# A change to a kernel

A Trainium2 kernel in Tile for eight cores. Each change is traced through the code before it is run; then its result is given, and at the end why.

## The inputs

From the reference program:

~~~python
kernel_name = 'mk_adaln_d1_jaxref_r8_9aa6c8'
~~~

The reference program's inputs, by name, type and shape, before any split over the cores:

~~~text
L0_attn_u: bfloat16 [4, 512, 256]
L0_attn_W_in: bfloat16 [4640, 256]
L0_attn_conv_w: bfloat16 [4352, 1, 4]
L0_attn_conv_b: bfloat16 [4352]
L0_attn_z_bias: bfloat16 [256]
L0_attn_D: bfloat16 [32]
L0_attn_W_out: bfloat16 [256, 256]
L0_ffn_W1: bfloat16 [1024, 256]
L0_ffn_W2: bfloat16 [256, 1024]
L0_ffn_W3: bfloat16 [1024, 256]
L0_c: bfloat16 [4, 256]
L0_wmod: bfloat16 [256, 1536]
~~~

## The kernel

This version passes the check below.

~~~python
import contextlib
import numpy as np
import ml_dtypes
from concourse import mybir
import concourse.bass as bass
from concourse.libnrt import (
    TRN2_NUM_CORES_PER_NODE,
    PhysicalAddress,
    get_dma_mask_from_physical,
    logical_to_physical_core_id,
)
AF = mybir.ActivationFunctionType
ALU = mybir.AluOpType
BF = mybir.dt.bfloat16
F32 = mybir.dt.float32
NODE = TRN2_NUM_CORES_PER_NODE
GROUP = [list(range(8))]
EPS = 1e-5
C_IDENT, C_DM, C_TM, C_PAD1, C_END1 = 0, 128, 160, 224, 256
C_U, C_TRI, C_O, C_ONE, C_BLK, C_END2 = 0, 128, 256, 384, 512, 528
def _constants():
    p = np.arange(128)
    k, m = p[:, None], p[None, :]
    same = (k // 64) == (m // 64)
    a = np.zeros((128, C_END1), np.float32)
    a[:, C_IDENT:C_DM] = k == m
    a[:, C_DM:C_TM] = (k % 32) == np.arange(32)[None, :]
    a[:, C_TM:C_PAD1] = (k % 64) <= np.arange(64)[None, :]
    b = np.zeros((128, C_END2), np.float32)
    b[:, C_U:C_TRI] = same & (k > m)
    b[:, C_TRI:C_O] = same & (k <= m)
    b[:, C_O:C_ONE] = same
    b[:, C_ONE:C_BLK] = 1.0
    b[:, C_BLK:C_END2] = (k // 64) == (np.arange(16)[None, :] // 8)
    h = np.array([[1.0]])
    while h.shape[0] < 128:
        h = np.block([[h, h], [h, -h]])
    h8 = h[:8, :8]
    h8k = np.einsum("ij,dc->idjc", h8, np.eye(32)).reshape(2, 128, 256).transpose(1, 0, 2).reshape(128, 512)
    return [t.astype(ml_dtypes.bfloat16) for t in (a, b, h, h8k)]
def _ranks(node_id_4):
    phys = [logical_to_physical_core_id(lg, node_id_4, trn_type="TRN2") for lg in range(NODE)]
    return {phys[lg]: (lg, phys) for lg in range(NODE)}
def _spread(mask, start, n):
    es = [e for e in range(16) if mask >> e & 1]
    return sum(1 << es[(start + i) % len(es)] for i in range(n))
def input_shard_spec():
    batch = ("core_a", "core_b")
    every = ("core_a", "core_b", "hbm")
    return {
        "L0_attn_u": (batch, None, None),
        "L0_c": (batch, None),
        "L0_attn_z_bias": ("hbm",),
        "L0_attn_D": ("hbm",),
        "L0_ffn_W1": (every, None),
        "L0_ffn_W3": (every, None),
        "L0_ffn_W2": (every, None),
    }
def kernel(tc, ins, outs):
    ET = mybir.EngineType
    with (
        tc.sbuf_pool(name="sb", bufs=1) as sb,
        tc.psum_pool(name="pa", bufs=2) as pa,
        tc.psum_pool(name="pb", bufs=4) as pb,
        tc.psum_pool(name="pc", bufs=2) as pc,
    ):
        with tc.manual_schedule(engines={ET.PE, ET.Activation, ET.DVE, ET.Pool}):
            with contextlib.ExitStack() as stack:
                _body(tc, ins, outs, sb, pa, pb, pc, stack)
def _body(tc, ins, outs, sb, pa, pb, pc, stack):
    nc = tc.nc
    V, S, G, PE = nc.vector, nc.scalar, nc.gpsimd, nc.tensor
    u = ins["L0_attn_u"]
    W = ins["L0_attn_W_in"]
    k1d, k2d, khd, k8d = [nc.inline_tensor(t, name=f"kc{i}") for i, t in enumerate(_constants())]
    def T(shape, dt, name):
        return sb.tile(shape, dt, name=name)
    def PA():
        return pa.tile([128, 512], F32, name="pa_t", tag="pa_t")
    def PB():
        return pb.tile([128, 512], F32, name="pb_t", tag="pb_t")
    def PC():
        return pc.tile([128, 512], F32, name="pc_t", tag="pc_t")
    def PCb():
        return pc.tile([128, 1024], BF, name="pc_t", tag="pc_t")
    def PBb():
        return pb.tile([128, 1024], BF, name="pb_t", tag="pb_t")
    def PAb():
        return pa.tile([128, 1024], BF, name="pa_t", tag="pa_t")
    K1 = T([128, C_END1], BF, "K1")
    K2 = T([128, C_END2], BF, "K2")
    HAD = T([128, 128], BF, "HAD")
    K8 = T([128, 2, 256], BF, "K8")
    x_t = T([128, 4, 256], BF, "x_t")
    crow = T([2, 128], BF, "crow")
    wm = T([128, 2, 1536], BF, "wm")
    WB = T([128, 8, 256], BF, "WB")
    WC = T([128, 8, 256], BF, "WC")
    Wx = T([128, 256], BF, "Wx")
    Wz = T([128, 256], BF, "Wz")
    WA = T([16, 256], BF, "WA")
    cw = T([9, 2, 512], BF, "cw")
    cb = T([17, 128], BF, "cb")
    zb = T([1, 128], BF, "zb")
    Db = T([128, 16], BF, "Db")
    W1 = T([128, 256], BF, "W1")
    W3 = T([128, 256], BF, "W3")
    W2 = T([128, 2, 128], BF, "W2")
    WO = T([128, 2, 256], BF, "WO")
    xo = T([128, 2, 256], BF, "xo")
    wmv = ins["L0_wmod"][:, :].rearrange("(k p) n -> p k n", p=128)
    cwd = ins["L0_attn_conv_w"]
    cbd = ins["L0_attn_conv_b"]
    D = nc.sync.dma_start
    E = nc.gpsimd.dma_start
    xv = u[0].rearrange("(t p) d -> p t d", p=128)
    E(out=K1[:], in_=k1d[:, :])
    D(out=x_t[:, 0:2], in_=xv[:, 0:2])
    S.dma_start(out=crow[:], in_=ins["L0_c"][:, :].rearrange("o (k p) -> (o k) p", p=128))
    S.dma_start(out=x_t[:, 2:4], in_=xv[:, 2:4])
    S.dma_start(out=wm[:, :, 0:512], in_=wmv[:, :, 0:512])
    S.preload_act_table_set("natural_log_exp_and_others")
    hs = nc.sync.partition_id() % 2
    hg = nc.gpsimd.partition_id() % 2
    def wrows(off, n):
        return W[bass.ds(hs * n + off, n), :]
    wbv = W[bass.ds(hs * 1024 + 256, 1024), :].rearrange("(n p) d -> p n d", p=128)
    wcv = W[bass.ds(hs * 1024 + 2304, 1024), :].rearrange("(n p) d -> p n d", p=128)
    D(out=WB[:, 0:4], in_=wbv[:, 0:4])
    D(out=WA[:], in_=wrows(4608, 16))
    D(out=WB[:, 4:8], in_=wbv[:, 4:8])
    for src in range(2):
        E(
            out=cw[src * 4:src * 4 + 4].rearrange("j g (i q) -> j (g i) q", i=4),
            in_=cwd[bass.ds(hg * 1024 + 256 + 2048 * src, 1024), :, :].rearrange("(a j r) o k -> j a (r o k)", a=8, j=4),
        )
    E(out=cw[8:9, 0, :], in_=cwd[bass.ds(hg * 128, 128), :, :].rearrange("(a r) o k -> a (r o k)", a=1))
    E(out=cb[16:17, :], in_=cbd[bass.ds(hg * 128, 128)].rearrange("(a q) -> a q", a=1))
    for src in range(2):
        E(
            out=cb[src * 8:src * 8 + 8, :],
            in_=cbd[bass.ds(hg * 1024 + 256 + 2048 * src, 1024)].rearrange("(t q) -> t q", q=128),
        )
    D(out=Wx[:], in_=wrows(0, 128))
    D(out=K2[:], in_=k2d[:, :])
    D(out=WC[:], in_=wcv)
    D(out=W1[:], in_=ins["L0_ffn_W1"][:, :])
    D(out=W3[:], in_=ins["L0_ffn_W3"][:, :])
    w2v = ins["L0_ffn_W2"][:, :].rearrange("d (a i p) -> a i d p", a=2, p=128)
    for a in range(2):
        D(out=W2[:, a], in_=w2v[a])
    D(out=K8[:].rearrange("p a b -> p (a b)"), in_=k8d[:, :])
    D(out=HAD[:], in_=khd[:, :])
    D(out=Wz[:], in_=wrows(4352, 128))
    E(out=zb[:], in_=ins["L0_attn_z_bias"][:].rearrange("(a q) -> a q", a=1))
    E(out=Db[:], in_=ins["L0_attn_D"][:].partition_broadcast(128))
    D(out=wm[:, :, 512:1536], in_=wmv[:, :, 512:1536])
    D(out=WO[:], in_=ins["L0_attn_W_out"][:, :].rearrange("(k p) c -> p k c", p=128))
    D(
        out=xo[:],
        in_=u[0].rearrange("(q h p) d -> h p q d", q=2, h=2)[bass.ds(hs, 1)].rearrange("h p q d -> p (h q) d"),
    )
    ident = K1[:, C_IDENT:C_DM]
    DM = K1[:, C_DM:C_TM]
    TM = K1[:, C_TM:C_PAD1]
    Um = K2[:, C_U:C_TRI]
    TRIm = K2[:, C_TRI:C_O]
    OBD = K2[:, C_O:C_ONE]
    ONE = K2[:, C_ONE:C_BLK]
    BLK = K2[:, C_BLK:C_END2]
    P = T([128, 17, 520], BF, "P")
    XC = T([128, 17, 512], BF, "XC")
    og = [[T([128, 2, 2, 256], BF, f"og{q}{f}") for f in range(2)] for q in range(2)]
    wrm = T([128, 512], BF, "wrm")
    nhalf = T([128, 4], F32, "nhalf")
    epsb = T([128, 1], F32, "epsb")
    V.memset(wrm[:], 0.0)
    V.memset(epsb[:], EPS)
    G.memset(nhalf[:], -0.5)
    G.memset(P[:, :, 0:3], 0.0)
    xb = T([128, 4, 8, 2, 16], BF, "xb")
    G.memset(xb[:].rearrange("p t i r c -> p (t i r c)").bitcast(F32), 0.0)
    def warm(n, alloc, tile_=None):
        w = tile_ or alloc()
        for _ in range(n):
            PE.matmul(w[:], lhsT=wrm[:, 0:128], rhs=wrm[:], start=True, stop=True)
    warm(9, PC)
    sc = T([128, 2], BF, "sc")
    scb = T([128, 2, 128], BF, "scb")
    modv = T([128, 8], F32, "modv")
    gac = T([128, 6], F32, "gac")
    zbp = T([1, 128], BF, "zbp")
    zbf = T([128, 1], F32, "zbf")
    def modvec(half):
        mvp = PC()
        for vi in range(2):
            for dc in range(2):
                col = vi * 2 + dc
                v0 = half * 768 + vi * 256 + dc * 128
                for k in range(2):
                    PE.matmul(
                        mvp[:, col:col + 1], lhsT=wm[:, k, v0:v0 + 128], rhs=sc[:, k:k + 1],
                        start=(k == 0), stop=(k == 1),
                    )
        if half:
            for dc in range(2):
                for k in range(2):
                    PE.matmul(
                        mvp[:, 4 + dc:5 + dc], lhsT=wm[:, k, 512 + dc * 128:640 + dc * 128], rhs=sc[:, k:k + 1],
                        start=(k == 0), stop=(k == 1),
                    )
            PE.matmul(mvp[:, 8:9], lhsT=zbp[:], rhs=ONE[0:1, 0:1], start=True, stop=True)
            V.tensor_copy(zbf[:], mvp[:, 8:9])
            V.tensor_scalar(gac[:, 0:2], in0=mvp[:, 4:6], scalar1=0.0, scalar2=2.0, op0=ALU.is_ge, op1=ALU.mult)
            S.activation(gac[:, 2:4], mvp[:, 4:6], AF.Abs)
            V.tensor_scalar(gac[:, 2:4], in0=gac[:, 2:4], scalar1=0.25, scalar2=None, op0=ALU.max)
        c0 = half * 4
        V.tensor_copy(modv[:, c0:c0 + 2], mvp[:, 0:2])
        V.tensor_scalar(modv[:, c0 + 2:c0 + 4], in0=mvp[:, 2:4], scalar1=1.0, scalar2=None, op0=ALU.add)
        if half:
            V.scalar_tensor_tensor(
                gac[:, 4:6], in0=gac[:, 0:2], scalar=1.0, in1=gac[:, 2:4], op0=ALU.subtract, op1=ALU.mult
            )
    WTx = T([128, 2, 128], BF, "WTx")
    WTz = T([128, 2, 128], BF, "WTz")
    WTA = T([128, 2, 16], BF, "WTA")
    WTB = T([128, 2, 1024], BF, "WTB")
    WTC = T([128, 2, 1024], BF, "WTC")
    def small_T(dst, src, n, eng="v", alloc=None):
        tp = (alloc or PCb)()
        for k in range(2):
            PE.transpose(tp[:, k * n:k * n + n], src[:n, k * 128:k * 128 + 128], ident[:n, :n])
        o = dst[:].rearrange("p k n -> p (k n)")
        if eng == "v":
            V.tensor_copy(o, tp[:, :2 * n])
        else:
            S.copy(o, tp[:, :2 * n])
    def big_T(dst, src, g, eng, alloc=None):
        for k in range(2):
            tp = (alloc[k] if isinstance(alloc, tuple) else alloc or PCb)()
            for i in range(4):
                PE.transpose(tp[:, i * 128:i * 128 + 128], src[:, g * 4 + i, k * 128:k * 128 + 128], ident)
            o = dst[:, k, g * 512:g * 512 + 512].rearrange("p (j i r) -> p i j r", i=4, j=4)
            s_ = tp[:, 0:512].rearrange("p (i j r) -> p i j r", i=4, j=4)
            if eng[k] == "v":
                V.tensor_copy(o, s_)
            else:
                S.copy(o, s_)
    e1 = T([2, 128], F32, "e1")
    sc2 = T([2, 128], BF, "sc2")
    st1 = T([128, 4, 6], F32, "st1")
    mv1 = T([128, 4, 2], F32, "mv1")
    rs1 = T([128, 4], F32, "rs1")
    xh = T([128, 4, 256], BF, "xh")
    hT = T([128, 2, 512], BF, "hT")
    def rstd1(t):
        S.activation(rs1[:, t:t + 2], mv1[:, t:t + 2, 1], AF.Ln, bias=epsb[:])
        S.activation(rs1[:, t:t + 2], rs1[:, t:t + 2], AF.Exp, scale=-0.5)
    def xhat(t):
        V.tensor_scalar(
            xh[:, t, :], in0=x_t[:, t, :], scalar1=mv1[:, t, 0:1], scalar2=rs1[:, t:t + 1],
            op0=ALU.subtract, op1=ALU.mult,
        )
    S.activation(e1[:], crow[:], AF.Exp, scale=-1.0)
    for q in range(2):
        V.memset(og[q][0][:].rearrange("p b r d -> p (b r d)").bitcast(F32), 0.0)
    V.bn_stats(st1[:, 0, :], x_t[:, 0, :])
    V.bn_stats(st1[:, 1, :], x_t[:, 1, :])
    V.tensor_scalar(e1[:], in0=e1[:], scalar1=1.0, scalar2=1e18, op0=ALU.add, op1=ALU.min)
    S.activation(e1[:], e1[:], AF.Ln)
    V.bn_aggr(mv1[:, 0, :], st1[:, 0, :])
    V.bn_aggr(mv1[:, 1, :], st1[:, 1, :])
    rstd1(0)
    S.activation(e1[:], e1[:], AF.Exp, scale=-1.0)
    V.bn_stats(st1[:, 2, :], x_t[:, 2, :])
    V.bn_stats(st1[:, 3, :], x_t[:, 3, :])
    V.bn_aggr(mv1[:, 2, :], st1[:, 2, :])
    V.bn_aggr(mv1[:, 3, :], st1[:, 3, :])
    rstd1(2)
    htp = [PAb(), PAb()]
    def xh_T(t):
        for dc in range(2):
            PE.transpose(htp[dc][:, t * 128:t * 128 + 128], xh[:, t, dc * 128:dc * 128 + 128], ident)
    V.tensor_tensor(sc2[:], in0=e1[:], in1=crow[:], op=ALU.mult)
    tp = PCb()
    PE.transpose(tp[:, 0:2], sc2[:], ident[:2, :2])
    big_T(WTB, WB, 0, "ss", PBb)
    xhat(0)
    xhat(1)
    V.tensor_copy(sc[:], tp[:, 0:2])
    xh_T(0)
    xh_T(1)
    xhat(2)
    xhat(3)
    G.tensor_copy(scb[:], sc[:].unsqueeze(2).to_broadcast([128, 2, 128]))
    modvec(0)
    small_T(WTA, WA, 16)
    xh_T(2)
    xh_T(3)
    V.tensor_scalar(
        hT[:, 0, :], in0=htp[0][:, 0:512], scalar1=modv[:, 2:3], scalar2=modv[:, 0:1], op0=ALU.mult, op1=ALU.add
    )
    S.activation(hT[:, 1, :], htp[1][:, 0:512], AF.Identity, scale=modv[:, 3:4], bias=modv[:, 1:2])
    small_T(WTx, Wx, 128, "s")
    big_T(WTB, WB, 1, "vv", PBb)
    cwT = T([128, 4, 18], BF, "cwT")
    cbT = T([128, 17], F32, "cbT")
    dg = T([128, 4, 16, 32], BF, "dg")
    dgx = T([128, 4, 128], BF, "dgx")
    cwp = PCb()
    for g in range(2):
        n = 9 - g
        for k in range(4):
            c0 = (g * 4 + k) * 10
            PE.transpose(cwp[:, c0:c0 + n], cw[:n, g].rearrange("j (q k) -> j k q", k=4)[:, k], ident[:n, :n])
    for g in range(2):
        V.tensor_copy(
            cwT[:, :, 0:16].rearrange("p k (s g j) -> p k s g j", s=2, g=2)[:, :, :, g, :],
            cwp[:, g * 40:g * 40 + 40].rearrange("p (k c) -> p k c", k=4)[:, :, 0:8].rearrange("p k (s j) -> p k s j", s=2),
        )
    V.tensor_copy(cwT[:, :, 16:17], cwp[:, 0:40].rearrange("p (k c) -> p k c", k=4)[:, :, 8:9])
    def diag(gg, eng):
        eng.tensor_tensor(
            dg[:, :, gg * 4:gg * 4 + 4, :],
            in0=DM.unsqueeze(1).unsqueeze(1).to_broadcast([128, 4, 4, 32]),
            in1=cwT[:, :, gg * 4:gg * 4 + 4].unsqueeze(3).to_broadcast([128, 4, 4, 32]), op=ALU.mult,
        )
    diag(0, V)
    for q in range(2):
        G.memset(og[q][1][:].rearrange("p b r d -> p (b r d)").bitcast(F32), 0.0)
    share = T([128, 768], BF, "share")
    fw = T([128, 8, 768], BF, "fw")
    hin = T([128, 256], BF, "hin")
    def ffn_weights():
        tp = PAb()
        for wi, w_ in enumerate((W1, W3)):
            for k in range(2):
                PE.transpose(tp[:, (wi * 2 + k) * 128:(wi * 2 + k) * 128 + 128], w_[:, k * 128:k * 128 + 128], ident)
        return tp
    def ffn_weights1(tp):
        hp = PB()
        for i in range(2):
            PE.matmul(hp[:, 0:256], lhsT=W2[:, i], rhs=K8[:, i], start=(i == 0), stop=(i == 1))
        V.tensor_copy(hin[:], hp[:, 0:256])
        V.tensor_copy(share[:, 0:512], tp[:, 0:512])
    def ffn_weights2():
        hp = PC()
        PE.matmul(hp[:, 0:256], lhsT=HAD[:], rhs=hin[:], start=True, stop=True)
        V.tensor_scalar(share[:, 512:768], in0=hp[:, 0:256], scalar1=1.0 / 32.0, scalar2=None, op0=ALU.mult)
    yr = [T([128, 2, 128], BF, f"yr{q}") for q in range(2)]
    def ffn_share():
        cc.remote_dma_broadcast_einops(fw[:], share[:], remote_sem=cc.sems[0], repeat="R p f -> S p R f")
        cc.wait_inc(cc.sems[0], 16, acquire=[fw[:]])
    ring = [0]
    def PR():
        ring[0] += 1
        return PA() if ring[0] % 2 else PC()
    def project(slot, lhs, alloc=None):
        ps = (alloc or PR)()
        for k in range(2):
            PE.matmul(ps[:], lhsT=lhs(k), rhs=hT[:, k, :], start=(k == 0), stop=(k == 1))
        if slot in ():
            V.tensor_copy(P[:, slot, 3:515], ps[:])
        else:
            S.copy(P[:, slot, 3:515], ps[:])
    def project_group(gg, js=range(4), alloc=None):
        WT, g = (WTB, gg) if gg < 2 else (WTC, gg - 2)
        for j in js:
            c0 = g * 512 + j * 128
            project(gg * 4 + j, lambda k: WT[:, k, c0:c0 + 128], alloc)
    def bias_evac(s_, src, eng, c=slice(0, 512)):
        if eng == "v":
            V.tensor_scalar(XC[:, s_, c], in0=src[:, c], scalar1=cbT[:, s_:s_ + 1], scalar2=None, op0=ALU.add)
        else:
            S.activation(XC[:, s_, c], src[:, c], AF.Identity, bias=cbT[:, s_:s_ + 1])
    cvb = {}
    def conv_mm(gg):
        cv = cvb[gg] = [PB() for _ in range(4)]
        for k in range(4):
            for i in range(4):
                for j in range(4):
                    PE.matmul(
                        cv[i][32 * j:32 * j + 32, :],
                        lhsT=dg[32 * i:32 * i + 32, k, gg * 4 + j, :],
                        rhs=P[32 * i:32 * i + 32, gg * 4 + j, k:k + 512],
                        start=(k == 0), stop=(k == 3),
                    )
    def conv_group(gg, eng):
        conv_mm(gg)
        for i in range(4):
            bias_evac(gg * 4 + i, cvb[gg][i], eng[i])
    def conv_half(gg, i, half, eng):
        bias_evac(gg * 4 + i, cvb[gg][i], eng, slice(256 * half, 256 * half + 256))
    adt = T([128, 4, 16], BF, "adt")
    ap_ = PC()
    for t in range(4):
        for k in range(2):
            PE.matmul(
                ap_[:, t * 16:t * 16 + 16], lhsT=hT[:, k, t * 128:t * 128 + 128], rhs=WTA[:, k, :],
                start=(k == 0), stop=(k == 1),
            )
    t1 = T([128, 64], F32, "t1")
    t2 = T([128, 64], F32, "t2")
    S.activation(t1[:], ap_[:, 0:64], AF.Abs)
    V.tensor_scalar(t2[:], in0=ap_[:, 0:64], scalar1=0.0, scalar2=None, op0=ALU.max)
    S.activation(t1[:], t1[:], AF.Exp, scale=-1.0)
    S.activation(t1[:], t1[:], AF.Ln, bias=1.0)
    V.scalar_tensor_tensor(
        adt[:].rearrange("p t h -> p (t h)"), in0=t1[:], scalar=-1.0, in1=t2[:], op0=ALU.mult, op1=ALU.subtract
    )
    R = T([128, 4, 16, 64], BF, "R")
    def rtile(t, eng):
        eng.tensor_tensor(
            R[:, t], in0=TM.unsqueeze(1).to_broadcast([128, 16, 64]),
            in1=adt[:, t, :].unsqueeze(2).to_broadcast([128, 16, 64]), op=ALU.mult,
        )
    for t in range(4):
        rtile(t, G)
    cc = stack.enter_context(
        tc.collective(
            replica_groups=GROUP, shared_outs=[fw[:], yr[0][:], yr[1][:]] + [og[q][f][:] for q in range(2) for f in range(2)], sems=7, alternate_barrier_sems=True
        )
    )
    project_group(0)
    cbp = PBb()
    PE.transpose(cbp[:, 0:17], cb[:], ident[:17, :17])
    diag(1, V)
    V.tensor_copy(cbT[:], cbp[:, 0:17])
    diag(2, V)
    V.tensor_tensor(
        dgx[:], in0=ident.unsqueeze(1).to_broadcast([128, 4, 128]),
        in1=cwT[:, :, 16:17].to_broadcast([128, 4, 128]), op=ALU.mult,
    )
    project_group(1, (0, 1))
    conv_group(0, "vvvv")
    project_group(1, (2, 3))
    project(16, lambda k: WTx[:, k, :])
    L = T([128, 8, 512], BF, "L")
    def lidx(g, e, cpp):
        return g * 4 + cpp * 2 + e
    def decay(cpp, g, e, alloc=None):
        sg = (alloc or PR)()
        PE.matmul(
            sg[:], lhsT=Um,
            rhs=R[:, 2 * cpp:2 * cpp + 2, 8 * g:8 * g + 8, :].rearrange("p c (t e) l -> p e c t l", e=2)[:, e],
            start=True, stop=True,
        )
        li = lidx(g, e, cpp)
        S.activation(L[:, li, :], sg[:], AF.Exp)
        G.tensor_tensor(
            L[:, li, :].rearrange("p (s l) -> p s l", l=64),
            in0=L[:, li, :].rearrange("p (s l) -> p s l", l=64),
            in1=TM.unsqueeze(1).to_broadcast([128, 8, 64]), op=ALU.mult,
        )
    dp = PC()
    for i, m_ in enumerate((Um, TRIm)):
        PE.matmul(dp[:, i * 64:i * 64 + 64], lhsT=m_, rhs=adt[:].rearrange("p t h -> p (t h)"), start=True, stop=True)
    av = adt[:].rearrange("p t (i e) -> p e t i", e=2)
    for e in range(2):
        for par in range(2):
            PE.matmul(
                dp[64 * e:64 * e + 64, 128 + 32 * par:160 + 32 * par],
                lhsT=OBD[:, 64 * par:64 * par + 64], rhs=av[:, e], start=True, stop=True,
            )
    dec = T([128, 2, 4, 16], F32, "dec")
    decH = T([128, 2, 4, 8], F32, "decH")
    S.activation(dec[:].rearrange("p a t h -> p (a t h)"), dp[:, 0:128], AF.Exp)
    S.activation(decH[:].rearrange("p r t i -> p (r t i)"), dp[:, 128:192], AF.Exp)
    gs = T([128, 256], F32, "gs")
    gm = T([128, 256], F32, "gm")
    gb = T([128, 256], BF, "gb")
    W2g = T([128, 8, 8, 32], BF, "W2g")
    WoT = T([128, 2, 256], BF, "WoT")
    def gates_mm():
        gp = PC()
        for k in range(2):
            PE.matmul(gp[:, 0:256], lhsT=scb[:, k, :], rhs=wm[:, k, 1280:1536], start=(k == 0), stop=(k == 1))
        return gp
    def gates(gp):
        S.activation(gm[:], gp[:, 0:256], AF.Abs)
        V.tensor_scalar(gs[:], in0=gp[:, 0:256], scalar1=0.0, scalar2=2.0, op0=ALU.is_ge, op1=ALU.mult)
        V.tensor_scalar(gm[:], in0=gm[:], scalar1=0.25, scalar2=None, op0=ALU.max)
        V.scalar_tensor_tensor(gb[:], in0=gs[:], scalar=1.0, in1=gm[:], op0=ALU.subtract, op1=ALU.mult)
    WOp = T([128, 4, 2, 8, 8], BF, "WOp")
    def wo_scale():
        for k in range(2):
            for e in range(2):
                V.tensor_scalar(
                    WOp[:, 2 * k:2 * k + 2, e],
                    in0=WO[:, k].rearrange("p (s i e q) -> p s i e q", s=2, e=2, q=8)[:, :, :, e, :],
                    scalar1=gac[:, 4 + k:5 + k], scalar2=None, op0=ALU.mult,
                )
    def wo_t():
        tp = PAb()
        for s_ in range(2):
            for k in range(2):
                PE.transpose(tp[:, s_ * 256 + k * 128:s_ * 256 + k * 128 + 128], WOp[:, k * 2 + s_].rearrange("p e i q -> p (e i q)"), ident)
        S.copy(WoT[:].rearrange("p s d -> p (s d)"), tp[:, 0:512])
    def w2gate(js):
        for i in js:
            G.tensor_tensor(
                W2g[:, i:i + 2],
                in0=fw[:, :, 512 + i * 32:512 + i * 32 + 64].rearrange("p r (i d) -> p i r d", i=2),
                in1=gb[:].rearrange("p (r d) -> p r d", r=8).unsqueeze(1).to_broadcast([128, 2, 8, 32]),
                op=ALU.mult,
            )
    xtok = T([128, 4, 16, 8], BF, "xtok")
    xd = T([128, 4, 16, 8], BF, "xd")
    xD = T([128, 4, 16, 8], BF, "xD")
    def conv_x():
        cx = PB()
        for k in range(4):
            PE.matmul(cx[:], lhsT=dgx[:, k, :], rhs=P[:, 16, k:k + 512], start=(k == 0), stop=(k == 3))
        bias_evac(16, cx, "v")
    def x_tok():
        tp = PAb()
        for t in range(4):
            PE.transpose(tp[:, t * 128:t * 128 + 128], XC[:, 16, t * 128:t * 128 + 128], ident)
        V.tensor_copy(xtok[:].rearrange("p t h q -> p (t h q)"), tp[:, 0:512])
        V.tensor_tensor(
            xd[:].rearrange("p t h q -> p (t h) q"), in0=xtok[:].rearrange("p t h q -> p (t h) q"),
            in1=dec[:, 0].rearrange("p t h -> p (t h)").unsqueeze(2).to_broadcast([128, 64, 8]), op=ALU.mult,
        )
    def x_blocks():
        for par in range(2):
            q0 = 64 * par
            G.tensor_copy(
                xb[q0:q0 + 64, :, :, par, :].rearrange("p t i c -> p (t i) c"),
                xtok[q0:q0 + 64].rearrange("p t (i e) q -> p (t i) (e q)", e=2),
            )
    def x_skip():
        G.tensor_tensor(
            xD[:], in0=xtok[:],
            in1=Db[:].unsqueeze(1).unsqueeze(3).to_broadcast([128, 4, 16, 8]), op=ALU.mult,
        )
    V.tensor_copy(
        zbp[:].rearrange("p (e i q) -> p e i q", e=2, i=8), zb[:].rearrange("p (i e q) -> p e i q", e=2, q=8)
    )
    decay(0, 0, 0)
    decay(0, 0, 1)
    conv_x()
    big_T(WTC, WC, 0, "ss", PBb)
    modvec(1)
    x_tok()
    decay(1, 0, 0)
    decay(1, 0, 1)
    conv_mm(1)
    tp = PCb()
    for k in range(2):
        PE.transpose(tp[:, k * 128:k * 128 + 128], Wz[:, k * 128:k * 128 + 128], ident)
    for i in range(4):
        bias_evac(4 + i, cvb[1][i], "svsv"[i])
    for e in range(2):
        V.tensor_copy(
            WTz[:, :, 64 * e:64 * e + 64].rearrange("p k (i q) -> p k i q", q=8),
            tp[:, 0:256].rearrange("p (k i e q) -> p k i e q", k=2, e=2, q=8)[:, :, :, e, :],
        )
    decay(0, 1, 0, PC)
    decay(0, 1, 1, PA)
    ftp = ffn_weights()
    wo_scale()
    project_group(2, (0, 1), PB)
    ffn_weights1(ftp)
    project_group(2, (2,), PC)
    big_T(WTC, WC, 1, "vv", PBb)
    Bt = T([128, 4, 1024], BF, "Bt")
    def btok(t, eng, alloc=None):
        tp = (alloc or PBb)()
        for i in range(8):
            PE.transpose(tp[:, i * 128:i * 128 + 128], XC[:, i, t * 128:t * 128 + 128], ident)
        if eng == "v":
            V.tensor_copy(Bt[:, t, :], tp[:])
        else:
            S.copy(Bt[:, t, :], tp[:])
    x_skip()
    x_blocks()
    btok(0, "v")
    project_group(2, (3,), PA)
    btok(1, "v")
    project_group(3, (0,), PC)
    decay(1, 1, 0, PC)
    btok(2, "v")
    project_group(3, (1,), PA)
    decay(1, 1, 1, PA)
    btok(3, "v")
    project_group(3, (2,), PA)
    diag(3, G)
    stb = [PC(), PC()]
    for t in range(4):
        for i in range(8):
            for par in range(2):
                PE.matmul(
                    stb[par][:, t * 128 + i * 16:t * 128 + i * 16 + 16],
                    lhsT=Bt[64 * par:64 * par + 64, t, i * 128:i * 128 + 128],
                    rhs=xd[64 * par:64 * par + 64, t, 2 * i:2 * i + 2, :],
                    start=True, stop=True,
                )
    conv_mm(2)
    project_group(3, (3,), PA)
    S.preload_act_table_set("silu_and_others")
    Sm = T([128, 4, 2, 8, 16], F32, "Sm")
    for par in range(2):
        V.tensor_tensor(
            Sm[:, :, par], in0=stb[par][:].rearrange("p (t i q) -> p t i q", t=4, i=8),
            in1=BLK.unsqueeze(1).unsqueeze(1).to_broadcast([128, 4, 8, 16]), op=ALU.mult,
        )
    bias_evac(8, cvb[2][0], "s")
    bias_evac(9, cvb[2][1], "v")
    bias_evac(10, cvb[2][2], "s")
    bias_evac(11, cvb[2][3], "v")
    wo_t()
    gp = gates_mm()
    ffn_weights2()
    ffn_share()
    Hb = T([128, 8, 128], BF, "Hb")
    Hf = [T([128, 128], F32, f"Hf{c}") for c in range(3)]
    smv = Sm[:].rearrange("p t r i q -> p (t r) (i q)")
    def hstep(c):
        if c == 0:
            G.tensor_copy(Hb[:, 1, :], smv[:, 0])
            return
        prev = smv[:, 0] if c == 1 else Hf[(c - 1) % 3][:]
        cur = Hf[c % 3][:]
        G.tensor_tensor(
            cur.rearrange("p (i q) -> p i q", q=16), in0=prev.rearrange("p (i q) -> p i q", q=16),
            in1=decH[:, c % 2, c // 2, :].unsqueeze(2).to_broadcast([128, 8, 16]), op=ALU.mult,
        )
        G.tensor_tensor(cur, in0=cur, in1=smv[:, c], op=ALU.add)
        G.tensor_copy(Hb[:, c + 1, :], cur)
    MT = T([128, 4, 8, 2, 64], BF, "MT")
    ST = T([128, 2, 512], BF, "ST")
    spb = {}
    def scores(cpp, g, alloc, stage=()):
        scores_mm(cpp, g, alloc)
        for e in range(2):
            scores_ev(cpp, g, e, e in stage)
    def scores_mm(cpp, g, alloc):
        sp = spb[cpp, g] = [alloc(), alloc()]
        for t in range(4):
            for c in range(2):
                i = g * 4 + t
                for par in range(2):
                    tok = (2 * cpp + c) * 128 + par * 64
                    for e in range(2):
                        s0 = (c * 4 + t) * 64
                        PE.matmul(
                            sp[e][64 * par:64 * par + 64, s0:s0 + 64],
                            lhsT=XC[64 * e:64 * e + 64, i, tok:tok + 64],
                            rhs=XC[64 * e:64 * e + 64, 8 + i, tok:tok + 64],
                            start=True, stop=True,
                        )
    def scores_ev(cpp, g, e, stage):
        li = lidx(g, e, cpp)
        src = spb[cpp, g][e][:]
        if stage:
            S.copy(ST[:, cpp, :], src)
            src = ST[:, cpp, :]
        V.tensor_tensor(
            MT[:, g * 2 + cpp, :, e, :], in0=src.rearrange("p (a l) -> p a l", l=64),
            in1=L[:, li, :].rearrange("p (a l) -> p a l", l=64), op=ALU.mult,
        )
    y1 = T([128, 4, 16, 8], BF, "y1")
    yib = [None, None]
    def inter_mm(q, alloc, cs=(0, 1, 2, 3)):
        if alloc is not None:
            yib[q] = alloc()
        yi = yib[q]
        if q == 0:
            PE.matmul(yi[0:64, 0:128], lhsT=wrm[:, 0:64], rhs=wrm[:, 0:128], start=True, stop=True)
        for c in [4 * q + j for j in cs if q or j]:
            par, t = c % 2, c // 2 - 2 * q
            for i in range(8):
                PE.matmul(
                    yi[64 * par:64 * par + 64, t * 128 + i * 16:t * 128 + i * 16 + 16],
                    lhsT=XC[:, 8 + i, c * 64:c * 64 + 64], rhs=Hb[:, c, i * 16:i * 16 + 16],
                    start=True, stop=True,
                )
    def inter_wide(t, alloc=None):
        if alloc is not None:
            yib[1] = alloc()
        yv = yib[1][:].rearrange("p (t r m) -> p t r m", t=2, r=2)
        for i in range(8):
            PE.matmul(
                yv[:, t, :, i * 16:i * 16 + 16], lhsT=XC[:, 8 + i, 256 + t * 128:384 + t * 128],
                rhs=Hb[:, 4 + 2 * t:6 + 2 * t, i * 16:i * 16 + 16], start=True, stop=True,
            )
    def inter_wide_y1():
        yv = yib[1][:].rearrange("p (t r h c) -> p t r h c", t=2, r=2, c=8)
        for par in range(2):
            ps = slice(64 * par, 64 * par + 64)
            V.tensor_tensor(
                y1[ps, 2:4], in0=yv[ps, :, par], in1=dec[ps, 1, 2:4].unsqueeze(3).to_broadcast([64, 2, 16, 8]), op=ALU.mult
            )
    def inter_y1(q):
        ts = slice(2 * q, 2 * q + 2)
        yi = yib[q]
        V.tensor_tensor(
            y1[:, ts].rearrange("p t h q -> p (t h) q"), in0=yi[:, 0:256].rearrange("p (a q) -> p a q", q=8),
            in1=dec[:, 1, ts].rearrange("p t h -> p (t h)").unsqueeze(2).to_broadcast([128, 32, 8]), op=ALU.mult,
        )
    y3 = T([128, 4, 2, 2, 64], BF, "y3")
    yT = T([128, 512], BF, "yT")
    ybank = [None, None]
    def outy(q, g, alloc=None):
        if alloc is not None and ybank[q] is None:
            ybank[q] = alloc()
        yv = ybank[q][:].rearrange("p (t r e i c) -> p t r e i c", t=2, r=2, e=2, i=8)
        for t in range(2):
            for i in range(4 * g, 4 * g + 4):
                PE.matmul(
                    yv[:, t, :, :, i, :], lhsT=MT[:, g * 2 + q, t * 4 + i % 4].rearrange("p e l -> p (e l)"),
                    rhs=xb[:, 2 * q + t, i].rearrange("p r (e c) -> p r e c", e=2),
                    start=(alloc is not None and t == 0 and i == 4 * g), stop=False, skip_group_check=True,
                )
    def yadd(q, src, stop):
        yv = ybank[q][:].rearrange("p (t r e i c) -> p t r e i c", t=2, r=2, e=2, i=8)
        xv = src[:, 2 * q:2 * q + 2].rearrange("p t (i e) c -> p t i e c", e=2)
        for e in range(2):
            for par in range(2):
                PE.matmul(
                    yv[64 * e:64 * e + 64, :, par, e], lhsT=ident[:, 64 * par:64 * par + 64], rhs=xv[:, :, :, e, :],
                    start=False, stop=stop, skip_group_check=True,
                )
    def yout(q):
        S.copy(y3[:, 2 * q:2 * q + 2].rearrange("p t r e c -> p (t r e c)"), ybank[q][:])
    def ytrans(q, n=0):
        tp = PB()
        warm(n, None, tp)
        for t in range(2):
            for par in range(2):
                c0 = (t * 2 + par) * 64
                for e in range(2):
                    PE.matmul(
                        tp[64 * e:64 * e + 64, c0:c0 + 64], lhsT=y3[:, 2 * q + t, par, e, :],
                        rhs=ident[:, 64 * e:64 * e + 64], start=True, stop=True,
                    )
        V.tensor_tensor(
            yT[:, 256 * q:256 * q + 256], in0=tp[:, 0:256], in1=gate[:, 256 * q:256 * q + 256], op=ALU.mult
        )
    def exchange(q):
        for arm in tc.SwitchCoreId([mybir.EngineType.Pool], n=4 * NODE):
            lg, phys = _ranks(arm.node_id_4 & 1)[arm.pa.phys]
            me = lg % 2
            for dst_lg in (lg ^ 1, lg):
                pa_ = PhysicalAddress.from_phys(phys[dst_lg])
                t0 = 256 * q + (dst_lg % 2) * 128
                cc.remote_dma(
                    yr[q][:, me, :], yT[:, t0:t0 + 128], remote_sem=cc.sems[1 + q],
                    pid=pa_.pnc, routing_id=pa_.rid,
                    dma_engine_mask=_spread(get_dma_mask_from_physical(arm.pa.phys, phys[dst_lg]), 8 * (dst_lg % 2), 8),
                )
        cc.wait_inc(cc.sems[1 + q], 16, acquire=[yr[q][:]])
    x2 = T([128, 2, 256], F32, "x2")
    xh2 = T([128, 2, 256], BF, "xh2")
    h2 = T([128, 2, 2, 128], BF, "h2")
    hid = T([128, 2, 8, 128], BF, "hid")
    sgt = T([128, 2, 4, 256], BF, "sgt")
    x3 = [T([128, 256], BF, f"x3{q}") for q in range(2)]
    l2s = [None, None]
    opb = [None, None]
    def oproj_x(q):
        opb[q] = PC()
        PE.matmul(opb[q][:, 0:256], lhsT=ident, rhs=xo[:, q, :], start=True, stop=False)
    def oproj(q):
        op_ = opb[q]
        for s_ in range(2):
            PE.matmul(op_[:, 0:256], lhsT=yr[q][:, s_, :], rhs=WoT[:, s_, :], start=False, stop=(s_ == 1))
        st = T([128, 6], F32, f"l2st{q}")
        mv = T([128, 2], F32, f"l2mv{q}")
        rs = T([128, 1], F32, f"l2rs{q}")
        V.bn_stats(st[:], op_[:, 0:256])
        V.bn_aggr(mv[:], st[:])
        l2s[q] = mv, rs
    def rstd2(q):
        mv, rs = l2s[q]
        S.copy(x2[:, q, :], opb[q][:, 0:256])
        V.tensor_scalar(rs[:], in0=mv[:, 1:2], scalar1=EPS, scalar2=None, op0=ALU.add)
        G.tensor_tensor(rs[:], in0=rs[:], in1=nhalf[:, 0:1], op=ALU.pow)
    def xhat2(q):
        mv, rs = l2s[q]
        V.tensor_scalar(
            xh2[:, q, :], in0=x2[:, q, :], scalar1=mv[:, 0:1], scalar2=rs[:], op0=ALU.subtract, op1=ALU.mult
        )
    h2b = [None, None]
    def h2t(q):
        tp = [PAb(), PCb()]
        for dc in range(2):
            PE.transpose(tp[dc][:, 0:128], xh2[:, q, dc * 128:dc * 128 + 128], ident)
        h2b[q] = tp
    def h2ev(q):
        tp = h2b[q]
        S.activation(h2[:, q, 1, :], tp[1][:, 0:128], AF.Identity, scale=modv[:, 7:8], bias=modv[:, 5:6])
        V.tensor_scalar(
            h2[:, q, 0, :], in0=tp[0][:, 0:128], scalar1=modv[:, 6:7], scalar2=modv[:, 4:5], op0=ALU.mult, op1=ALU.add
        )
    ffb = {}
    def ffn1_mm(q, j, pre=None):
        pg = ffb[q, j] = pre if pre is not None else PB()
        for w_ in range(2):
            for i in range(2):
                d0 = w_ * 256 + i * 128
                for k in range(2):
                    c0 = (w_ * 2 + k) * 128
                    PE.matmul(
                        pg[:, d0:d0 + 128], lhsT=fw[:, j * 2 + i, c0:c0 + 128], rhs=h2[:, q, k, :],
                        start=(k == 0), stop=(k == 1),
                    )
    def ffn1_ev(q, j):
        pg = ffb[q, j]
        S.activation(sgt[:, q, j, :], pg[:, 0:256], AF.Silu)
        V.tensor_tensor(
            hid[:, q, 2 * j:2 * j + 2, :].rearrange("p a n -> p (a n)"), in0=sgt[:, q, j, :], in1=pg[:, 256:512],
            op=ALU.mult,
        )
    def ffn1(q, js):
        for j in js:
            ffn1_mm(q, j)
            ffn1_ev(q, j)
    def ffn2(q):
        fo = PC()
        for i in range(8):
            PE.matmul(
                fo[:, 0:256], lhsT=hid[:, q, i, :], rhs=W2g[:, i].rearrange("p r d -> p (r d)"),
                start=(i == 0), stop=(i == 7),
            )
        V.tensor_tensor(x3[q][:], in0=fo[:, 0:256], in1=x2[:, q, :], op=ALU.add)
    ov = outs[0][:, :, :].rearrange("b (q h p) d -> q b p h d", q=2, h=2)
    def gather(q):
        near, far = cc.sems[3 + q], cc.sems[5 + q]
        for arm in tc.SwitchCoreId([mybir.EngineType.Pool], n=4 * NODE):
            lg, phys = _ranks(arm.node_id_4 & 1)[arm.pa.phys]
            r = lg % 8
            dst = phys[lg - r]
            pa_ = PhysicalAddress.from_phys(dst)
            cc.remote_dma(
                og[q][r // 4][:, r // 2 % 2, r % 2, :], x3[q][:], remote_sem=far if r >= 4 else near,
                pid=pa_.pnc, routing_id=pa_.rid,
                dma_engine_mask=get_dma_mask_from_physical(arm.pa.phys, dst),
            )
            if r == 0:
                bits = [get_dma_mask_from_physical(phys[lg + i], dst).bit_count() for i in range(8)]
                cc.wait_inc(near, sum(bits[:4]), acquire=[og[q][0][:]])
                cc.wait_inc(far, sum(bits[4:]), acquire=[og[q][1][:]])
        for b in range(4):
            D(out=ov[q, b], in_=og[q][b // 2][:, b % 2])
    for c in range(7):
        hstep(c)
    gates(gp)
    w2gate((0, 2, 4))
    scores(0, 0, PA)
    zp = PC()
    for k in range(2):
        PE.matmul(zp[:], lhsT=WTz[:, k, :], rhs=hT[:, k, :], start=(k == 0), stop=(k == 1))
    gate = T([128, 512], BF, "gate")
    S.activation(gate[:], zp[:], AF.Silu, bias=zbf[:])
    conv_mm(3)
    for i in range(4):
        conv_half(3, i, 0, "svsv"[i])
    outy(0, 0, PC)
    yadd(0, xD, False)
    scores_mm(0, 1, PA)
    conv_half(3, 0, 1, "s")
    conv_half(3, 1, 1, "v")
    scores_ev(0, 1, 0, False)
    scores_ev(0, 1, 1, True)
    inter_mm(0, PC)
    inter_y1(0)
    for i in (2, 3):
        conv_half(3, i, 1, "s")
    scores_mm(1, 0, PB)
    ybank[1] = PB()
    warm(1, None, ybank[1])
    scores_ev(1, 0, 0, False)
    scores_ev(1, 0, 1, True)
    outy(0, 1)
    yadd(0, y1, True)
    yout(0)
    scores_mm(1, 1, PA)
    inter_wide(0, PC)
    outy(1, 0, PB)
    scores_ev(1, 1, 0, False)
    ytrans(0)
    exchange(0)
    scores_ev(1, 1, 1, True)
    inter_wide(1)
    inter_wide_y1()
    yadd(1, xD, False)
    oproj_x(0)
    outy(1, 1)
    oproj(0)
    yadd(1, y1, True)
    yout(1)
    rstd2(0)
    w2gate((6,))
    oproj_x(1)
    ytrans(1)
    exchange(1)
    pre = PB()
    warm(2, None, pre)
    xhat2(0)
    h2t(0)
    h2ev(0)
    oproj(1)
    rstd2(1)
    ffn1_mm(0, 0, pre)
    ffn1_ev(0, 0)
    xhat2(1)
    ffn1_mm(0, 1)
    ffn1_ev(0, 1)
    ffn1_mm(0, 2)
    ffn1_mm(0, 3)
    h2t(1)
    ffn1_ev(0, 2)
    ffn1_ev(0, 3)
    h2ev(1)
    ffn2(0)
    gather(0)
    ffn1(1, range(4))
    ffn2(1)
    gather(1)
~~~

## The check

Each version is built for the chip and then run in the instruction-level simulator with its race detector on. The run must end, and the outputs must be finite and agree with the reference within bounds. A version can fail by a data race, a semaphore race, a deadlock, NaN or inf, wrong values, a read of memory that it has not written, or a refusal by the build. The simulator fills memory that was never written with NaN and refuses most reads of bytes that still belong to an earlier tile. Tile gives a tile its slot at its first write; tiles of one tag take their slots in the order in which the code first writes them, while other ready work may be reordered; a deadlock over slots is found when the kernel is built.

## Change 1, to the kernel above

~~~diff
--- before.py
+++ after.py
@@ -438,19 +438,75 @@
     L = T([128, 8, 512], BF, "L")
     def lidx(g, e, cpp):
         return g * 4 + cpp * 2 + e
-    def decay(cpp, g, e, alloc=None):
+    def lmask(cpp, g, e, eng):
+        li = lidx(g, e, cpp)
+        eng.tensor_tensor(
+            L[:, li, :].rearrange("p (s l) -> p s l", l=64),
+            in0=L[:, li, :].rearrange("p (s l) -> p s l", l=64),
+            in1=TM.unsqueeze(1).to_broadcast([128, 8, 64]), op=ALU.mult,
+        )
+    def decay(cpp, g, e, alloc=None, meng=G):
         sg = (alloc or PR)()
         PE.matmul(
             sg[:], lhsT=Um,
             rhs=R[:, 2 * cpp:2 * cpp + 2, 8 * g:8 * g + 8, :].rearrange("p c (t e) l -> p e c t l", e=2)[:, e],
             start=True, stop=True,
         )
-        li = lidx(g, e, cpp)
-        S.activation(L[:, li, :], sg[:], AF.Exp)
-        G.tensor_tensor(
-            L[:, li, :].rearrange("p (s l) -> p s l", l=64),
-            in0=L[:, li, :].rearrange("p (s l) -> p s l", l=64),
-            in1=TM.unsqueeze(1).to_broadcast([128, 8, 64]), op=ALU.mult,
+        S.activation(L[:, lidx(g, e, cpp), :], sg[:], AF.Exp)
+        if meng is not None:
+            lmask(cpp, g, e, meng)
+    def project_half(gg, j, h, alloc, eng):
+        ps = alloc()
+        for jj in range(2):
+            c0 = (gg - 2) * 512 + (j + jj) * 128
+            for k in range(2):
+                PE.matmul(
+                    ps[:, jj * 256:jj * 256 + 256], lhsT=WTC[:, k, c0:c0 + 128], rhs=hT[:, k, 256 * h:256 * h + 256],
+                    start=(k == 0), stop=(k == 1),
+                )
+        o = P[:, gg * 4 + j:gg * 4 + j + 2, 3 + 256 * h:259 + 256 * h]
+        i_ = ps[:].rearrange("p (j c) -> p j c", j=2)
+        if eng == "v":
+            V.tensor_copy(o, i_)
+        else:
+            S.copy(o, i_)
+    cvh = {}
+    def conv_hmm(gg, h, banks, col):
+        cvh[gg, h] = banks, col
+        for k in range(4):
+            for i in range(4):
+                for j in range(4):
+                    PE.matmul(
+                        banks[i][32 * j:32 * j + 32, col:col + 256],
+                        lhsT=dg[32 * i:32 * i + 32, k, gg * 4 + j, :],
+                        rhs=P[32 * i:32 * i + 32, gg * 4 + j, 256 * h + k:256 * h + k + 256],
+                        start=(k == 0), stop=(k == 3),
+                    )
+    def conv_hev(gg, h, i, eng):
+        banks, col = cvh[gg, h]
+        s_ = gg * 4 + i
+        o, src = XC[:, s_, 256 * h:256 * h + 256], banks[i][:, col:col + 256]
+        if eng == "v":
+            V.tensor_scalar(o, in0=src, scalar1=cbT[:, s_:s_ + 1], scalar2=None, op0=ALU.add)
+        else:
+            S.activation(o, src, AF.Identity, bias=cbT[:, s_:s_ + 1])
+    stb = []
+    Sm = T([128, 4, 2, 8, 16], F32, "Sm")
+    def states():
+        stb.extend([PC(), PC()])
+        for t in range(4):
+            for i in range(8):
+                for par in range(2):
+                    PE.matmul(
+                        stb[par][:, t * 128 + i * 16:t * 128 + i * 16 + 16],
+                        lhsT=Bt[64 * par:64 * par + 64, t, i * 128:i * 128 + 128],
+                        rhs=xd[64 * par:64 * par + 64, t, 2 * i:2 * i + 2, :],
+                        start=True, stop=True,
+                    )
+    def states_ev(par):
+        V.tensor_tensor(
+            Sm[:, :, par], in0=stb[par][:].rearrange("p (t i q) -> p t i q", t=4, i=8),
+            in1=BLK.unsqueeze(1).unsqueeze(1).to_broadcast([128, 4, 8, 16]), op=ALU.mult,
         )
     dp = PC()
     for i, m_ in enumerate((Um, TRIm)):
@@ -476,8 +532,9 @@
         for k in range(2):
             PE.matmul(gp[:, 0:256], lhsT=scb[:, k, :], rhs=wm[:, k, 1280:1536], start=(k == 0), stop=(k == 1))
         return gp
+    def gates_abs(gp):
+        S.activation(gm[:], gp[:, 0:256], AF.Abs)
     def gates(gp):
-        S.activation(gm[:], gp[:, 0:256], AF.Abs)
         V.tensor_scalar(gs[:], in0=gp[:, 0:256], scalar1=0.0, scalar2=2.0, op0=ALU.is_ge, op1=ALU.mult)
         V.tensor_scalar(gm[:], in0=gm[:], scalar1=0.25, scalar2=None, op0=ALU.max)
         V.scalar_tensor_tensor(gb[:], in0=gs[:], scalar=1.0, in1=gm[:], op0=ALU.subtract, op1=ALU.mult)
@@ -491,7 +548,7 @@
                     scalar1=gac[:, 4 + k:5 + k], scalar2=None, op0=ALU.mult,
                 )
     def wo_t():
-        tp = PAb()
+        tp = PCb()
         for s_ in range(2):
             for k in range(2):
                 PE.transpose(tp[:, s_ * 256 + k * 128:s_ * 256 + k * 128 + 128], WOp[:, k * 2 + s_].rearrange("p e i q -> p (e i q)"), ident)
@@ -563,6 +620,7 @@
     ffn_weights1(ftp)
     project_group(2, (2,), PC)
     big_T(WTC, WC, 1, "vv", PBb)
+    decay(1, 1, 0, PA, V)
     Bt = T([128, 4, 1024], BF, "Bt")
     def btok(t, eng, alloc=None):
         tp = (alloc or PBb)()
@@ -572,63 +630,36 @@
             V.tensor_copy(Bt[:, t, :], tp[:])
         else:
             S.copy(Bt[:, t, :], tp[:])
+    btok(0, "v")
+    ffn_weights2()
+    ffn_share()
+    decay(1, 1, 1, PC, None)
+    btok(1, "v")
+    lmask(1, 1, 1, V)
+    project_group(2, (3,), PA)
+    S.preload_act_table_set("silu_and_others")
+    btok(2, "v")
+    diag(3, G)
     x_skip()
     x_blocks()
-    btok(0, "v")
-    project_group(2, (3,), PA)
-    btok(1, "v")
-    project_group(3, (0,), PC)
-    decay(1, 1, 0, PC)
-    btok(2, "v")
-    project_group(3, (1,), PA)
-    decay(1, 1, 1, PA)
+    project_half(3, 0, 0, PC, "v")
     btok(3, "v")
-    project_group(3, (2,), PA)
-    diag(3, G)
-    stb = [PC(), PC()]
-    for t in range(4):
-        for i in range(8):
-            for par in range(2):
-                PE.matmul(
-                    stb[par][:, t * 128 + i * 16:t * 128 + i * 16 + 16],
-                    lhsT=Bt[64 * par:64 * par + 64, t, i * 128:i * 128 + 128],
-                    rhs=xd[64 * par:64 * par + 64, t, 2 * i:2 * i + 2, :],
-                    start=True, stop=True,
-                )
-    conv_mm(2)
-    project_group(3, (3,), PA)
-    S.preload_act_table_set("silu_and_others")
-    Sm = T([128, 4, 2, 8, 16], F32, "Sm")
-    for par in range(2):
-        V.tensor_tensor(
-            Sm[:, :, par], in0=stb[par][:].rearrange("p (t i q) -> p t i q", t=4, i=8),
-            in1=BLK.unsqueeze(1).unsqueeze(1).to_broadcast([128, 4, 8, 16]), op=ALU.mult,
-        )
-    bias_evac(8, cvb[2][0], "s")
-    bias_evac(9, cvb[2][1], "v")
-    bias_evac(10, cvb[2][2], "s")
-    bias_evac(11, cvb[2][3], "v")
-    wo_t()
-    gp = gates_mm()
-    ffn_weights2()
-    ffn_share()
+    project_half(3, 2, 0, PA, "s")
     Hb = T([128, 8, 128], BF, "Hb")
-    Hf = [T([128, 128], F32, f"Hf{c}") for c in range(3)]
+    Hp = [T([128, 128], F32, f"Hp{c}") for c in range(2)]
     smv = Sm[:].rearrange("p t r i q -> p (t r) (i q)")
     def hstep(c):
         if c == 0:
             G.tensor_copy(Hb[:, 1, :], smv[:, 0])
             return
-        prev = smv[:, 0] if c == 1 else Hf[(c - 1) % 3][:]
-        cur = Hf[c % 3][:]
+        prod = Hp[c % 2]
         G.tensor_tensor(
-            cur.rearrange("p (i q) -> p i q", q=16), in0=prev.rearrange("p (i q) -> p i q", q=16),
+            prod[:].rearrange("p (i q) -> p i q", q=16), in0=Hb[:, c, :].rearrange("p (i q) -> p i q", q=16),
             in1=decH[:, c % 2, c // 2, :].unsqueeze(2).to_broadcast([128, 8, 16]), op=ALU.mult,
         )
-        G.tensor_tensor(cur, in0=cur, in1=smv[:, c], op=ALU.add)
-        G.tensor_copy(Hb[:, c + 1, :], cur)
+        G.tensor_tensor(Hb[:, c + 1, :], in0=prod[:], in1=smv[:, c], op=ALU.add)
     MT = T([128, 4, 8, 2, 64], BF, "MT")
-    ST = T([128, 2, 512], BF, "ST")
+    ST = T([128, 4, 512], BF, "ST")
     spb = {}
     def scores(cpp, g, alloc, stage=()):
         scores_mm(cpp, g, alloc)
@@ -653,8 +684,9 @@
         li = lidx(g, e, cpp)
         src = spb[cpp, g][e][:]
         if stage:
-            S.copy(ST[:, cpp, :], src)
-            src = ST[:, cpp, :]
+            st_ = ST[:, (g * 2 + e) % 4, :]
+            S.copy(st_, src)
+            src = st_
         V.tensor_tensor(
             MT[:, g * 2 + cpp, :, e, :], in0=src.rearrange("p (a l) -> p a l", l=64),
             in1=L[:, li, :].rearrange("p (a l) -> p a l", l=64), op=ALU.mult,
@@ -723,9 +755,8 @@
                 )
     def yout(q):
         S.copy(y3[:, 2 * q:2 * q + 2].rearrange("p t r e c -> p (t r e c)"), ybank[q][:])
-    def ytrans(q, n=0):
-        tp = PB()
-        warm(n, None, tp)
+    def ytrans(q, alloc):
+        tp = alloc()
         for t in range(2):
             for par in range(2):
                 c0 = (t * 2 + par) * 64
@@ -816,14 +847,17 @@
         for j in js:
             ffn1_mm(q, j)
             ffn1_ev(q, j)
+    fsc = T([128, 256], F32, "fsc")
     def ffn2(q):
         fo = PC()
         for i in range(8):
-            PE.matmul(
-                fo[:, 0:256], lhsT=hid[:, q, i, :], rhs=W2g[:, i].rearrange("p r d -> p (r d)"),
-                start=(i == 0), stop=(i == 7),
-            )
-        V.tensor_tensor(x3[q][:], in0=fo[:, 0:256], in1=x2[:, q, :], op=ALU.add)
+            w2 = W2g[:, i] if q else fw[:, :, 512 + i * 32:544 + i * 32]
+            PE.matmul(fo[:, 0:256], lhsT=hid[:, q, i, :], rhs=w2, start=(i == 0), stop=(i == 7))
+        if q:
+            V.tensor_tensor(x3[q][:], in0=fo[:, 0:256], in1=x2[:, q, :], op=ALU.add)
+        else:
+            V.tensor_tensor(fsc[:], in0=fo[:, 0:256], in1=gb[:], op=ALU.mult)
+            V.tensor_tensor(x3[q][:], in0=fsc[:], in1=x2[:, q, :], op=ALU.add)
     ov = outs[0][:, :, :].rearrange("b (q h p) d -> q b p h d", q=2, h=2)
     def gather(q):
         near, far = cc.sems[3 + q], cc.sems[5 + q]
@@ -843,75 +877,95 @@
                 cc.wait_inc(far, sum(bits[4:]), acquire=[og[q][1][:]])
         for b in range(4):
             D(out=ov[q, b], in_=og[q][b // 2][:, b % 2])
+    conv_hmm(2, 0, [PB() for _ in range(4)], 0)
+    conv_hev(2, 0, 0, "s")
+    conv_hev(2, 0, 1, "v")
+    conv_hev(2, 0, 2, "s")
+    conv_hev(2, 0, 3, "v")
+    states()
+    states_ev(0)
+    conv_hmm(3, 0, cvh[2, 0][0], 256)
+    scores_mm(0, 0, PA)
+    conv_hev(3, 0, 0, "s")
+    conv_hev(3, 0, 1, "s")
+    conv_hev(3, 0, 2, "v")
+    conv_hev(3, 0, 3, "s")
+    states_ev(1)
     for c in range(7):
         hstep(c)
-    gates(gp)
-    w2gate((0, 2, 4))
-    scores(0, 0, PA)
-    zp = PC()
+    scores_ev(0, 0, 0, False)
+    scores_ev(0, 0, 1, True)
+    scores_mm(0, 1, PC)
+    zp = PB()
     for k in range(2):
         PE.matmul(zp[:], lhsT=WTz[:, k, :], rhs=hT[:, k, :], start=(k == 0), stop=(k == 1))
     gate = T([128, 512], BF, "gate")
+    scores_ev(0, 1, 0, True)
+    scores_ev(0, 1, 1, True)
     S.activation(gate[:], zp[:], AF.Silu, bias=zbf[:])
-    conv_mm(3)
-    for i in range(4):
-        conv_half(3, i, 0, "svsv"[i])
-    outy(0, 0, PC)
+    outy(0, 0, PA)
     yadd(0, xD, False)
-    scores_mm(0, 1, PA)
-    conv_half(3, 0, 1, "s")
-    conv_half(3, 1, 1, "v")
-    scores_ev(0, 1, 0, False)
-    scores_ev(0, 1, 1, True)
+    project_half(3, 0, 1, PB, "s")
+    outy(0, 1)
     inter_mm(0, PC)
     inter_y1(0)
-    for i in (2, 3):
-        conv_half(3, i, 1, "s")
-    scores_mm(1, 0, PB)
-    ybank[1] = PB()
-    warm(1, None, ybank[1])
+    project_half(3, 2, 1, PA, "v")
+    yadd(0, y1, True)
+    yout(0)
+    conv_hmm(2, 1, [PB() for _ in range(4)], 0)
+    wo_t()
+    conv_hev(2, 1, 1, "v")
+    conv_hev(2, 1, 0, "s")
+    ytrans(0, PA)
+    exchange(0)
+    conv_hev(2, 1, 3, "v")
+    conv_hev(2, 1, 2, "s")
+    conv_hmm(3, 1, cvh[2, 1][0], 256)
+    gp = gates_mm()
+    gates_abs(gp)
+    scores_mm(1, 0, PA)
+    conv_hev(3, 1, 0, "s")
+    conv_hev(3, 1, 1, "v")
+    conv_hev(3, 1, 2, "s")
+    conv_hev(3, 1, 3, "v")
+    gates(gp)
+    oproj_x(0)
     scores_ev(1, 0, 0, False)
     scores_ev(1, 0, 1, True)
-    outy(0, 1)
-    yadd(0, y1, True)
-    yout(0)
-    scores_mm(1, 1, PA)
-    inter_wide(0, PC)
+    oproj(0)
+    rstd2(0)
+    scores_mm(1, 1, PB)
+    scores_ev(1, 1, 0, True)
+    xhat2(0)
+    scores_ev(1, 1, 1, True)
     outy(1, 0, PB)
-    scores_ev(1, 1, 0, False)
-    ytrans(0)
-    exchange(0)
-    scores_ev(1, 1, 1, True)
+    yadd(1, xD, False)
+    h2t(0)
+    h2ev(0)
+    inter_wide(0, PB)
     inter_wide(1)
     inter_wide_y1()
-    yadd(1, xD, False)
-    oproj_x(0)
     outy(1, 1)
-    oproj(0)
     yadd(1, y1, True)
     yout(1)
-    rstd2(0)
-    w2gate((6,))
-    oproj_x(1)
-    ytrans(1)
-    exchange(1)
+    w2gate((0, 2))
     pre = PB()
-    warm(2, None, pre)
-    xhat2(0)
-    h2t(0)
-    h2ev(0)
-    oproj(1)
-    rstd2(1)
     ffn1_mm(0, 0, pre)
     ffn1_ev(0, 0)
-    xhat2(1)
+    oproj_x(1)
+    ytrans(1, PB)
+    exchange(1)
     ffn1_mm(0, 1)
     ffn1_ev(0, 1)
     ffn1_mm(0, 2)
+    oproj(1)
+    rstd2(1)
+    w2gate((4, 6))
+    ffn1_ev(0, 2)
     ffn1_mm(0, 3)
+    xhat2(1)
+    ffn1_ev(0, 3)
     h2t(1)
-    ffn1_ev(0, 2)
-    ffn1_ev(0, 3)
     h2ev(1)
     ffn2(0)
     gather(0)
~~~

### Trace

1. The diff in order.
   - `lmask` is split out of `decay`, with the mask engine selectable.
   - `project_half` writes `P` in 256-column halves. `conv_hmm`/`conv_hev` convolve halves into four given banks at `col`.
   - `states`/`states_ev` wrap the old `stb`/`Sm` code.
   - `gates_abs` is split from `gates`; `wo_t` moves from PA to PC.
   - `ffn_weights2`, `ffn_share`, the silu preload and `diag(3, G)` move earlier.
   - `Hf` becomes `Hp`, and the recurrence reads bf16 `Hb`. `ST` grows to 4 rows.
   - `ytrans` takes an allocator and loses its warm-up. `ffn2(0)` reads `fw` and multiplies by `gb` afterwards, through the new `fsc`.
   - The tail is reordered, and the warm-ups of `ybank[1]` and `pre` go.

2. `lmask`. Does a mask get lost? `decay(1, 1, 0, PA, V)` masks L[6] on V. `decay(1, 1, 1, PC, None)` leaves L[7] to `lmask(1, 1, 1, V)` after `btok(1)`. Both follow the Exp through the tracked `L` tile, and both precede `scores_ev(1, 1, *)`. The earlier six keep G, so every index 0..7 is masked once.

3. `project_half` bounds. h=0 writes `P` columns 3..258; h=1 writes 259..514. `conv_hmm` with h=0, k=3 reads 3..258; k=0 reads 0..255, with 0..2 memset. With h=1, reads run from 256 to 514. Slots 12,13 and 14,15 get h=0 before `conv_hmm(3, 0, ...)`, and h=1 before `conv_hmm(3, 1, ...)`. The weight offset is (3-2)*512+(j+jj)*128, equal to `project_group`'s c0. Its two start groups in a bank run one after the other, so the second clear meets no open sum.

4. Sharing banks between groups 2 and 3. Could `conv_hmm(3, 0, cvh[2, 0][0], 256)` clear an unfinished sum? The Trainium skill's PSUM page says `first_mm` clears written-bits over the whole bank for the written quadrants, and not the data. Group 2's k=3 matmuls are earlier in PE program order, so its sums are complete. The four `conv_hev(2, 0, i)` readers come earlier in the code, and Tile orders a same-bank write after those reads. Within a call, row tile i owns bank i and j owns a quadrant, so no two row tiles meet in one bank.

5. PA slots (2).
   - `decay(1,1,0)`, `project_group(2,(3,))` and `project_half(3,2,0)` are each evacuated by S.
   - `scores_mm(0,0)` takes both; V and S release them in `scores_ev(0,0,*)`.
   - `outy(0, 0, PA)` takes one until `yout(0)`, and `project_half(3,2,1)` takes the other.
   - `ytrans(0, PA)` follows, its read being the gate multiply on V. `scores_mm(1,0)` takes two, then `h2t(0)` takes one.
   Each release precedes its dependent PE work in every engine's order.

6. PC slots (2). After `project_half(3,0,0)`, `states()` takes both, and V releases them at `states_ev(0)` and `states_ev(1)`. `scores_mm(0, 1, PC)` on PE waits for `states_ev(1)`. Does V wait for that PE work first? V's preceding `conv_hev(3, 0, 2, "v")` needs only `conv_hmm(3, 0)`, already issued, so no cycle. Then come `inter_mm(0)`, `wo_t`, `gates_mm`, `oproj_x(0)`, `h2t(0)`, `oproj_x(1)`, `h2t(1)`, `ffn2(0)`, `ffn2(1)`. `oproj_x(0)` needs the `WoT` copy on S; `h2t(0)` needs `gates(gp)` on V, which sits before `scores_ev(1, 0, 0, False)`. Both are upstream.

7. PB slots (4).
   - Four conv banks are released by `conv_hev(3,0,*)`, then `zp` and `project_half(3,0,1)`.
   - The next four conv banks need those two evacuated. S runs Silu, the copy, then `yout(0)`, whose PE inputs precede `conv_hmm(2, 1, ...)`.
   - `scores_mm(1,1)` takes two, `outy(1,0,PB)` a third, `inter_wide(0, PB)` the fourth.
   - `pre` reuses the first scores slot, freed by S's copy for `scores_ev(1, 1, 0, True)`; `ytrans(1, PB)` the second.
   - `ffn1_mm(0,1)` needs `inter_wide_y1`, `ffn1_mm(0,2)` needs `yout(1)`, `ffn1_mm(0,3)` needs `ffn1_ev(0,0)`. All are earlier.

8. Removed warm-ups. Does anything read unwritten PSUM? `outy(1, 0, PB)` now allocates, since `ybank[1]` is None; its first matmul has start at t=0, i=0 over all 128 partitions, so the whole bank's bits clear. i 0..3 and 4..7 come from `outy(1, 0)` and `outy(1, 1)`, covering all 512 columns. `yadd(1, xD, False)` between them overwrites where bits are clear, and `outy(1, 1)` adds there and overwrites elsewhere at the other e. Per quadrant and column that is consistent, because each e occupies whole quadrants. `pre` gets four 128-column groups, filling 512. `ytrans` writes 0..255 and reads 0..255.

9. Scores and tokens. `scores_mm(0,*)` uses tokens 0..255 of XC 0..7 (complete) and XC 8..15 half 0. `scores_mm(1,0)` needs XC 8..11 half 1, from `conv_hev(2,1,*)`; `scores_mm(1,1)` needs XC 12..15 half 1, from `conv_hev(3,1,*)`. `inter_wide` reads 256..511 of all eight, later. `ST` rows 1,2,3 for cpp=0 are rewritten for cpp=1 after V's tracked reads.

10. Recurrence. c=0 copies smv[0] to Hb[1]; c=1 forms Hp[1] from Hb[1]*decH, plus smv[1], into Hb[2]; c=6 writes Hb[7]. The algebra is unchanged, but the carried state is rounded to bf16 at each of six steps. That is about 2^-9 relative each, the size at which `inter_*` already consumed it. GpSimd operands are all SBUF. Some accuracy is lost, though little.

11. `ffn2(0)`. W2g[p,i,r,d] was fw*gb[r*32+d], and output column r*32+d now gets the same factor after the sum. `gb` is identical on each partition, because `scb` broadcasts. `gb` is written in `gates`, well before. rhs `fw[:, :, 512+i*32:544+i*32]` is [128,8,32] into 256 columns. V takes one PSUM input only. W2g pairs (0,2) and (4,6) cover 0..7 before `ffn2(1)`.

12. Communication and tables. `ffn_share` needs `share[:, 0:512]` from `ffn_weights1` and 512..767 from `ffn_weights2`, both ahead. Its 16 on sems[0] has one wait, and the later order exchange 0, 1, gather 0, 1 is kept. Can Pool starve `diag(3, G)`? The share depends on nothing Pool does later, so every core sends. The silu preload follows the last Exp; Identity, Abs, copies and Silu follow it.

13. Space. `ST` adds 2 KiB and `fsc` 1 KiB, while `Hf`→`Hp` frees 0.5 KiB. Growth of 2.5 KiB is small.

14. Weighing. The riskiest new access is the second convolution into columns 256..511 of banks still being read. The `conv_hev` reads traced before it, with finished groups, close it. The bf16 state is the remaining numeric doubt. No slot cycle or unwritten read turned up, so the forecast is a pass.

Verdict before the run: it passes the check (chance of passing: 83 in 100).

### Result

The version passed the check.

## Why change 1 passed

A near version deadlocked:

~~~text
concourse.bass_interp.DeadlockException: Deadlock detected!
Tile pb_t_1193 (needed by I-1194, InstMatmult from kernel.py::765) is waiting for a slot of tag 'pb_t' (without tag= or offset=, a tile's tag is its name) of pool 'pb' (bufs=4); all of that tag's slots are held by pb_t_1117, pb_t_1118, pb_t_1119, pb_t_1120.
If the tiles on a line above must be live at the same time, raise bufs= for their tag or give some of them another tag.
Core 0, ins I-1195, InstMatmult from kernel.py::765 deadlocked waiting for instruction I-1194, InstMatmult from kernel.py::765 to start in instruction I-1195
[cut]
~~~

From that version to this one:

~~~diff
--- before.py
+++ after.py
@@ -756,7 +756,6 @@
     def yout(q):
         S.copy(y3[:, 2 * q:2 * q + 2].rearrange("p t r e c -> p (t r e c)"), ybank[q][:])
-    def ytrans(q, n=0):
-        tp = PB()
-        warm(n, None, tp)
+    def ytrans(q, alloc):
+        tp = alloc()
         for t in range(2):
             for par in range(2):
@@ -918,5 +917,5 @@
     conv_hev(2, 1, 1, "v")
     conv_hev(2, 1, 0, "s")
-    ytrans(0)
+    ytrans(0, PA)
     exchange(0)
     conv_hev(2, 1, 3, "v")
@@ -955,5 +954,5 @@
     ffn1_ev(0, 0)
     oproj_x(1)
-    ytrans(1)
+    ytrans(1, PB)
     exchange(1)
     ffn1_mm(0, 1)
~~~

The tightest place is `ytrans(0, PA)`, which stands between two uses of the same four PB banks. `conv_hmm(2, 1, [PB() for _ in range(4)], 0)` takes every slot of the tag. `conv_hmm(3, 1, cvh[2, 1][0], 256)` writes those tiles again, and the `conv_hev(3, 1, ...)` calls read them last. A tile keeps its slot until its last accessor, so the earlier `conv_hev(2, 1, ...)` reads free nothing.

In the near version `tp = PB()` stood inside `ytrans`, and `warm(0, ...)` emitted nothing, so the first transpose matmul had to get a fifth pb_t slot. PE follows the written order under `manual_schedule`: that matmul waited for the banks, while `conv_hmm(3, 1, ...)`, which must run before they go free, stood behind it on PE. The message shows this: pb_t_1193, needed by I-1194, waits with pb_t_1117 to pb_t_1120 holding all four slots. Its line 765, counted from `def yout(q):` at line 756 in the hunk header, is the `PE.matmul(` of `ytrans`. Of the two calls only `ytrans(0)` changes its pool in the repair, since `ytrans(1, PB)` keeps PB.

PA is open there: its last two tiles are read out by `yout(0)` and by the V copy of `project_half(3, 2, 1, PA, "v")`, neither of which needs later PE work. `ytrans(1, PB)` still draws on PB, and builds. The deciding rule, slot release after the last use with PE in written order, comes from the message and code.

On a chip. No chip run of this version is shown, and a pass in the simulator leaves that open.

The trace in hindsight. The forecast was right. Steps 5 and 7 carry it: step 5 places `ytrans(0, PA)` after `yout(0)` and the `project_half(3,2,1)` copy, step 7 counts the PB tiles. Neither says that all four PB slots stay held from `conv_hmm(2, 1, ...)` to `conv_hev(3, 1, ...)`, the window that the near version hit. Step 14 instead ranks the second convolution into shared banks as riskiest.

The result settles step 10's doubt about the bf16 state, within the check's bounds.

To carry over. When tiles that are filled in two passes hold every slot of their pool tag, list every allocation of that tag between the first pass and the second; one whose first write stands ahead of the second pass on the same in-order engine deadlocks.
